# A change to a kernel

A Trainium2 kernel in raw Bass. Each change is traced through the code before it is run; then its result is given, and at the end why.

## The inputs

The reference program's inputs, by name, type and shape:

~~~text
x: float32 [3125, 16]
src: int32 [100000]
dst: int32 [100000]
edge_attr_16: float32 [100000, 16]
edge_attr_8: float32 [100000, 8]
edge_type_8: int32 [100000]
node_vec1: float32 [3125, 1]
L0_gnn_W1: float32 [16, 256]
L0_gnn_b1: float32 [256]
L0_gnn_W2: float32 [256, 256]
L0_gnn_b2: float32 [256]
L0_gnn_root: float32 [16, 16]
L0_gnn_bias: float32 [16]
L0_gnn_gamma: float32 [16]
L0_gnn_beta: float32 [16]
L1_gnn_W_msg_tp: float32 [16, 8, 16]
L1_gnn_W_msg_lin: float32 [16, 16]
L1_gnn_W_upd_tp: float32 [16, 16, 16]
L1_gnn_W_upd_lin: float32 [16, 16]
L2_gnn_W1: float32 [8, 16, 16]
L2_gnn_root1: float32 [16, 16]
L2_gnn_b1: float32 [16]
L2_gnn_W2: float32 [8, 16, 16]
L2_gnn_root2: float32 [16, 16]
L2_gnn_b2: float32 [16]
~~~

## The kernel

This version passes the check below. Parts that the changes do not touch are left out, as marked.

~~~python
import numpy as np
import concourse.bass as bass
from concourse import mybir
from contextlib import ExitStack
ALU = mybir.AluOpType
ACT = mybir.ActivationFunctionType
AX = mybir.AxisListType
F32 = mybir.dt.float32
BF16 = mybir.dt.bfloat16
F16 = mybir.dt.float16
I32 = mybir.dt.int32
N_NODES, F, RELATIONS = 3125, 16, 8
EP, T = 125, 8
E = 100000
# ... lines 15 to 20 stand in the diff
GROUPS = LOCAL // LO
SLOTS = NP * LOCAL
HI = SLOTS // LO
FULL = N_NODES // LOCAL
REST = N_NODES - FULL * LOCAL
HID = F * F
PART = 3 * F
W = LO * F
SRC, DST, SRC_KEY, SRC_HI, SRC_LO, DST_HI, DST_LO, DST_KEY, TYPE, FIELDS = range(10)
EPS = 1e-5
def build(nc, A, out):
    with ExitStack() as ctx:
        def sb(name, shape, dt=F32):
            return ctx.enter_context(nc.sbuf_tensor(name, shape, dt))
        def sem(name):
            return ctx.enter_context(nc.semaphore(name))
        events = {}
        def ev(name):
            if name not in events:
                events[name] = sem(name)
            return events[name]
        meta_d = nc.dram_tensor("edge_fields", [EP, CHUNKS, FIELDS * T], I32).ap()
        table0 = nc.dram_tensor("table_l0", [SLOTS, 2 * F], F32).ap()
# ... lines 44 to 50 stand in the diff
        count_key = sb("count_key", [EP, LO * RELATIONS])
        valid = sb("valid", [NP, LOCAL])
        part_of_row = sb("part_of_row", [128, 3])
# ... lines 54 to 64 left out
        bd["msg"] = sb("bd_msg", [128, LO, RELATIONS * F])
# ... lines 66 to 72 left out
        t0 = sb("t0", [NP, LOCAL, F])
        t1 = sb("t1", [NP, LOCAL, F])
# ... lines 75 to 84 left out
        degT = sb("degT", [LO, NP, GROUPS])
        in_scale = sb("in_scale", [NP, LOCAL])
        out_scale = sb("out_scale", [NP, LOCAL])
# ... lines 88 to 94 stand in the diff
        typ = sb("types", [EP, TILES], I32)
# ... lines 96 to 101 stand in the diff
        ea_rest = sb("ea_rest", [EP, T, F])
        ea_rest2 = sb("ea_rest2", [EP, T, F])
        ea8 = sb("ea8", [EP, 2, T, RELATIONS])
        stack = sb("stack", [EP, 2, T, 8, F], BF16)
# ... lines 106 to 116 stand in the diff
        parts = sb("parts", [EP, 2, T, PART], BF16)
        is_lo = sb("is_lo", [EP, 2, T, LO])
        is_type = sb("is_type", [EP, T, RELATIONS])
# ... lines 120 to 122 left out
        one_hot = sb("one_hot", [EP, 2, T, HI], BF16)
# ... lines 124 to 127 left out
        acc = ctx.enter_context(nc.psum_tensor("acc", [128, HI], F32))
        counts = ctx.enter_context(nc.psum_tensor("counts", [128, HI], F32))
        eaT_ps = ctx.enter_context(nc.psum_tensor("eaT_ps", [128, T, EP + 1], BF16))
        bank = [ctx.enter_context(nc.psum_tensor(f"bank{i}", [128, 512], F32)) for i in range(5)]
        PHASES = ("l0", "l1", "l2a", "l2b", "l3")
        S = {}
        for ph in PHASES:
            S[ph] = {
                "rows_in": [sem(f"{ph}_rows_in{s}") for s in range(2)],
                "step": sem(f"{ph}_vector_step"),
            }
        fields_in = [sem(f"fields_in{s}") for s in range(2)]
        masked = sem("mask_ready")
        operands = sem("operands_ready")
        added = sem("chunk_added")
        def before(ph):
# ... lines 144 to 149 stand in the diff
        ea_split = sem("ea_rest_ready")
        ea_turned = sem("ea_transposed")
        eaT_ready = sem("eaT_ready")
        h1_made = sem("h1_made")
        h1_ready = sem("h1_relu_done")
        w_made = sem("edge_weights_made")
# ... lines 156 to 162 stand in the diff
        lo_field = {"l0": DST_LO, "l1": SRC_LO, "l2a": DST_LO, "l2b": DST_LO, "l3": DST_LO}
        ORDER = {
# ... lines 165 to 175 stand in the diff
            return not isinstance(chunk, int) or chunk >= n
        def all_chunks(eng, body, after_first=None):
            for s in range(2):
                body(s, 0, s)
            if after_first:
                after_first()
            with eng.Fori(1, PAIRS) as pair:
                for s in range(2):
                    body(2 * pair + s, pair, s)
        def pairs_of_ends(eng, body):
            for s in range(2):
                body(s, 0, s, False)
            with eng.Fori(1, PAIRS - 1) as pair:
                for s in range(2):
# ... lines 190 to 195 stand in the diff
        @block.sync
        def _(sp):
            sp.dma_start(src[:], A["src"].rearrange("(p t) -> p t", p=EP)).then_inc(ev("src_in"), 16)
            sp.dma_start(dst[:], A["dst"].rearrange("(p t) -> p t", p=EP)).then_inc(ev("dst_in"), 16)
            sp.dma_start(typ[:], A["edge_type_8"].rearrange("(p t) -> p t", p=EP)).then_inc(ev("type_in"), 16)
            sp.dma_start(valid[:], A["c_valid"]).then_inc(ev("consts_in"), 16)
            sp.dma_start(ident[:], A["c_ident"]).then_inc(ev("consts_in"), 16)
# ... lines 203 to 208 stand in the diff
            for k in range(8):
                sp.dma_start(w1[k * F:(k + 1) * F, :], A["L0_gnn_W1"]).then_inc(ev("w1_in"), 16)
            for a in range(2):
                sp.dma_start(b1[:, a:a + 1], A["L0_gnn_b1"][a * 128:(a + 1) * 128][:, None]).then_inc(ev("w1_in"), 16)
            sp.dma_start(w2[:], A["L0_gnn_W2"].rearrange("(a p) n -> p a n", a=2)).then_inc(ev("w2_in"), 16)
            for i, k in enumerate(("L0_gnn_bias", "L0_gnn_gamma", "L0_gnn_beta", "L2_gnn_b1", "L2_gnn_b2")):
                sp.dma_start(rows16[:, i, :], A[k][None, :].to_broadcast([NP, F])).then_inc(ev("rows16_in"), 16)
            sp.wait_ge(ev("diagonals_cleared"), len(bd))
            blocks = {"b2": A["L0_gnn_b2"].rearrange("(i o) -> i o", o=F), "root": A["L0_gnn_root"],
                      "lin": A["L1_gnn_W_msg_lin"], "upd_lin": A["L1_gnn_W_upd_lin"],
                      "root1": A["L2_gnn_root1"], "root2": A["L2_gnn_root2"]}
            for lo in range(LO):
                rows = slice(lo * F, (lo + 1) * F)
# ... lines 222 to 227 stand in the diff
                        sp.dma_start(bd[k][rows, rows], blocks[k]).then_inc(ev("diagonals_in"), 16)
                    sp.dma_start(bd["msg"][rows, lo, :],
                                 A["L1_gnn_W_msg_tp"].rearrange("i j h -> i (j h)")).then_inc(ev("diagonals_in"), 16)
                    sp.dma_start(bd["upd"][rows, lo, :].rearrange("h (i k) -> h i k", k=F),
                                 A["L1_gnn_W_upd_tp"].rearrange("i h k -> h i k")).then_inc(ev("diagonals_in"), 16)
                    for k, w in (("rel1", "L2_gnn_W1"), ("rel2", "L2_gnn_W2")):
                        sp.dma_start(bd[k][rows, lo, :, :], A[w].rearrange("r i o -> i r o")).then_inc(ev("diagonals_in"), 16)
            sp.wait_ge(ev("fields_made"), 1)
            sp.dma_start(meta_d.rearrange("p c (k t) -> p c k t", k=FIELDS), fields_all[:]).then_inc(ev("fields_stored"), 16)
# ... lines 237 to 242 stand in the diff
                        if later(chunk, 2):
                            sp.wait_ge(ea_split, 2 * (chunk - 2) + 1)
                        sp.dma_start(ea[:, s].rearrange("p t f -> p (t f)"),
                                     ea_d[:, bass.ds(chunk, 1), :].rearrange("p c n -> p (c n)")).then_inc(ea_in[s], 16)
                    if later(chunk, 2):
                        sp.wait_ge(S[ph]["step"], done(ph, FIELDS_READ[ph], chunk - 2))
                    sp.dma_start(fields[:, s].rearrange("p k t -> p (k t)"),
                                 meta_d[:, bass.ds(chunk, 1), :].rearrange("p c n -> p (c n)")).then_inc(fields_in[s], 16)
                    if ph == "l1":
                        sp.dma_start(ea8[:, s].rearrange("p t f -> p (t f)"),
                                     ea8_d[:, bass.ds(chunk, 1), :].rearrange("p c n -> p (c n)")).then_inc(ea8_in[s], 16)
                all_chunks(sp, body, later_weights if ph == "l0" else None)
            def store_table(ph, stage, where):
                sp.wait_ge(ev(f"{ph}_stage_ready"), 1)
                sp.dma_start(where, stage).then_inc(ev(f"{ph}_table_in"), 16)
            store_table("l0", stage0[:].rearrange("p l f -> p (l f)"), table0.rearrange("(p l) f -> p (l f)", p=NP))
            stream("l0")
            store_table("l1", stage1[:].rearrange("p l f -> p (l f)"), table1.rearrange("(p l) f -> p (l f)", p=NP))
# ... lines 261 to 269 stand in the diff
            sp.wait_ge(ev("stored"), 16 * len(as_nodes))
        @block.gpsimd
        def _(pool):
# ... lines 273 to 275 left out
            pool.memset(ones[:], 1.0).then_inc(ev("ones_set"), 1)
            def gathers(ph):
                pool.wait_ge(ev(f"{ph}_table_in"), 16)
# ... lines 279 to 290 stand in the diff
                        ).then_inc(S[ph]["rows_in"][s], 16)
                all_chunks(pool, body)
# ... lines 293 to 295 left out
        def _(pe):
            def add_chunk(ph, chunk, s, tiles=range(T), first=False, last=False):
                for t in tiles:
                    for k in range(3):
                        mm = pe.matmul(acc[:, :], stationary[:, s, k, t, :, :].rearrange("p a b -> p (a b)"),
                                       one_hot[:, s, t, :], start=first and t == 0 and k == 0,
                                       stop=last and t == T - 1 and k == 2)
                    if ph == "l0":
                        mm = pe.matmul(counts[0:LO * RELATIONS, :], key_mask[:, s, t, :], one_hot[:, s, t, :],
                                       start=first and t == 0, stop=last and t == T - 1)
                    if ph == "l1":
                        mm = pe.matmul(counts[0:LO, :], lo_bf[:, s, t, :], one_hot[:, s, t, :],
                                       start=first and t == 0, stop=last and t == T - 1)
                if T - 1 in tiles:
                    mm.then_inc(added, 1)
            def turn_h(name):
                pe.wait_ge(ev(f"{name}_h"), 1)
                for c in range(GROUPS):
                    mm = pe.transpose(bank[0][:, c * NP:(c + 1) * NP], h[:, c * LO:(c + 1) * LO, :].rearrange("p l f -> p (l f)"),
# ... lines 315 to 317 left out
            def times(name, into, w):
                for c in range(GROUPS):
                    mm = pe.matmul(into[0:NP, c * W:(c + 1) * W], hT[:, c, :], bd[w][:, :], start=True, stop=True)
                mm.then_inc(ev(name), 1)
            def wide(name, w):
                flat = bd[w][:].rearrange("p a b c -> p (a b c)") if len(bd[w].shape) == 4 else bd[w][:].rearrange("p a b -> p (a b)")
# ... lines 324 to 328 left out
            def turn_back(ph, source=None, ready=None):
                pe.wait_ge(ev(ready or f"{ph}_aggT"), 1)
# ... lines 331 to 337 stand in the diff
            times("l0_root_made", bank[2], "root")
            pe.wait_ge(ev("w1_stacked"), 1)
# ... lines 340 to 345 left out
            def turn_ea(chunk, s):
# ... lines 347 to 349 left out
                for t in range(T):
                    mm = pe.transpose(eaT_ps[:, t, 0:EP],
# ... lines 352 to 361 left out
            def edge_weights(chunk):
                pe.wait_ge(h1_ready, 4 * chunk + 4)
                for q in range(T // 2):
                    if q >= 2 or later(chunk, 1):
                        pe.wait_ge(w_used, 4 * chunk + q - 1)
                    for j in range(2):
                        t = 2 * q + j
                        for half in range(2):
                            mm = pe.matmul(bank[2 + q % 2][0:EP, j * HID:(j + 1) * HID],
# ... lines 371 to 373 left out
            def l0(chunk, pair, s, last):
# ... lines 375 to 401 left out
            KW = LO * RELATIONS
            for c in range(GROUPS):
# ... lines 404 to 410 stand in the diff
                    pe.wait_ge(operands, before(ph) + chunk + 1)
                    add_chunk(ph, chunk, s, first=isinstance(chunk, int) and chunk == 0)
                all_chunks(pe, body)
                pe.wait_ge(ev("zeros_set"), 1)
                mm = pe.matmul(acc[:, :], zero_stationary, zero_moving, start=False, stop=True)
# ... lines 416 to 421 stand in the diff
                      start=True, stop=True).then_inc(ev("l1_lin"), 1)
            pe.wait_ge(ev("degT_ready"), 1)
            for c in range(GROUPS):
                mm = pe.transpose(bank[4][0:NP, c * LO:(c + 1) * LO], degT[:, :, c], ident[0:LO, 0:LO])
            mm.then_inc(ev("deg_turned"), 1)
# ... lines 427 to 435 left out
            times("u_lin", bank[1], "upd_lin")
            for k in ("1", "2"):
                ph = "l2" + "ab"[int(k) - 1]
# ... lines 439 to 447 stand in the diff
            def masks(ph, chunk, s):
                act.wait_ge(S[ph]["step"], done(ph, "is_lo", chunk))
                if later(chunk, 2):
                    act.wait_ge(operands, before(ph) + chunk - 1)
                if ph == "l1":
                    if later(chunk, 2):
                        act.wait_ge(added, before(ph) + chunk - 1)
                    act.copy(lo_bf[:, s], is_lo[:, s])
                act.copy(mask[:, s].rearrange("p t a f -> p (t a) f"),
                         is_lo[:, s].rearrange("p t a -> p (t a)")[:, :, None].to_broadcast([EP, T * LO, F])
                         ).then_inc(masked, 1)
# ... lines 459 to 466 left out
            def relation_rows(name, stage):
                for i in range(2 * GROUPS):
                    act.wait_ge(ev(f"{name}_wide"), i + 1)
                    source = bank[2 + i % 2][0:NP, :]
                    if name == "l1":
                        ins = act.copy(stage[:, 4 * i:4 * i + 4, 0:RELATIONS * F],
                                       source.rearrange("p (a b) -> p a b", a=4))
                    else:
# ... lines 475 to 480 stand in the diff
                if k == 0:
                    act.wait_ge(ea_in[s], 16 * (pair + 1))
                    if later(chunk, 2):
# ... lines 484 to 486 left out
                source = (ea[:, s], ea_rest[:], ea_rest2[:])[k]
# ... lines 488 to 492 left out
            def l0(chunk, pair, s, last):
# ... lines 494 to 513 left out
            def l1(chunk, pair, s):
# ... lines 515 to 522 left out
            act.mul(aggT[:].rearrange("p a b -> p (a b)"), bank[0][:, 0:HI],
                    float(1.0 / np.float32(np.sqrt(F)))).then_inc(ev("l1_aggT"), 1)
            act.wait_ge(ev("u_raw"), 1)
            act.activation(h[:], t0[:], ACT.Silu, scale=float(1.0 / np.float32(np.sqrt(F * F)))).then_inc(ev("u_h"), 1)
# ... lines 527 to 542 stand in the diff
            count = [0]
            def link(ins, event=None):
                if event:
                    ins.then_inc(ev(event), 1)
                    dve.wait_ge(ev(event), 1)
                    return
                count[0] += 1
                ins.then_inc(chained, 1)
                dve.wait_ge(chained, count[0])
            def over(v, n=F):
                return v[:, :, None].to_broadcast([NP, LOCAL, n])
# ... lines 554 to 570 left out
            def flat(t):
                return t[:].rearrange("p l f -> p (l f)")
# ... lines 573 to 586 left out
                dve.tensor_copy(field(lo).bitcast(F32), by_chunk(work2))
            link(dve.tensor_scalar(work[:], work2[:], 3, None, ALU.logical_shift_left))
            link(dve.tensor_tensor(work2[:], work[:], typ[:], ALU.bitwise_or))
# ... lines 590 to 598 stand in the diff
            dve.wait_ge(ev("w1_in"), 160)
            link(dve.tensor_copy(w1_hi[:], w1[:]))
            link(dve.tensor_tensor(w1_rest[:], w1[:], w1_hi[:], ALU.subtract))
# ... lines 602 to 611 left out
            def scalar_field(s, k, t):
                return fields[:, s, k, t:t + 1].bitcast(F32)
# ... lines 614 to 617 left out
            class Steps:
                def __init__(self, ph, chunk, s):
                    self.ph, self.chunk, self.s = ph, chunk, s
                def mark(self, ins):
                    ins.then_inc(S[self.ph]["step"], 1)
                def wait(self, name):
                    dve.wait_ge(S[self.ph]["step"], done(self.ph, name, self.chunk))
            def one_hots(ph, s, tiles):
                for t in tiles:
                    dve.tensor_scalar(one_hot[:, s, t, :], count_hi[:, :], scalar_field(s, hi_field[ph], t), None, ALU.is_equal)
# ... lines 628 to 630 left out
            def split(st, source, between):
                s = st.s
                st.mark(dve.tensor_copy(parts[:, s, :, 0:F], source))
                between(0)
                st.wait("hi")
                st.mark(dve.tensor_tensor(rest[:], source, parts[:, s, :, 0:F], ALU.subtract))
                between(1)
                st.wait("rest")
                st.mark(dve.tensor_copy(parts[:, s, :, F:2 * F], rest[:]))
                between(2)
                st.wait("mid")
                st.mark(dve.tensor_tensor(parts[:, s, :, 2 * F:3 * F], rest[:], parts[:, s, :, F:2 * F], ALU.subtract))
                between(3)
            def to_stationary(ph, chunk, s, source, ready=None):
                dve.wait_ge(masked, before(ph) + chunk + 1)
                for k in range(3):
                    if k == 2 and ready:
                        ready()
                    ins = dve.tensor_tensor(stationary[:, s, k], mask[:, s],
                                            source[:, s, :, k * F:(k + 1) * F][:, :, None, :].to_broadcast([EP, T, LO, F]), ALU.mult)
                ins.then_inc(operands, 1)
# ... lines 652 to 658 left out
                st = Steps("l0", chunk, s)
# ... lines 660 to 725 left out
            dve.wait_ge(ev("l1_wide_read"), 2 * GROUPS)
            link(dve.tensor_copy(stat[:, 0:1], stage1[:, 0, 0:1]), "l1_stage_ready")
            def l1(chunk, pair, s):
                st = Steps("l1", chunk, s)
                dve.wait_ge(fields_in[s], fields_in_by("l1", pair))
                slot_free("l1", chunk)
# ... lines 732 to 744 stand in the diff
                st.mark(dve.tensor_tensor(is_type[:], is_type[:], gathered1[:, s, :, RELATIONS * F:], ALU.mult))
                one_hots("l1", s, (3,))
                st.wait("weighed")
# ... lines 748 to 756 left out
            for i in range(4 * GROUPS):
# ... lines 758 to 762 left out
                ins = dve.tensor_reduce(t0[:, 2 * i:2 * i + 2, :], gated[:, i % 2].rearrange("p l i k -> p l k i"), AX.X, ALU.add)
# ... lines 764 to 767 left out
            link(dve.tensor_scalar(flat(t1), bank[1][0:NP, :], float(1.0 / np.float32(np.sqrt(F))), None, ALU.mult))
            link(dve.tensor_tensor(x[:], rooted[:], t1[:], ALU.add))
            layernorm("ln2", signal="l2a_h")
# ... lines 771 to 778 stand in the diff
                link(dve.tensor_copy(stat[:, 0:1], stage2[:, 0:1]), f"{ph}_stage_ready")
                def l2(chunk, pair, s):
                    st = Steps(ph, chunk, s)
                    dve.wait_ge(fields_in[s], fields_in_by(ph, pair))
# ... lines 783 to 797 stand in the diff
                if k == "a":
                    link(dve.tensor_scalar(h[:], t0[:], 0.0, None, ALU.max), "l2b_h")
# ... lines 800 to 802 left out
            link(dve.tensor_reduce(stat[:], t1[:], AX.X, ALU.add), "exp_sum")
            dve.wait_ge(ev("log_done"), 1)
# ... lines 805 to 826 stand in the diff
            link(dve.tensor_tensor(t1[:], t0[:], x[:], ALU.add), "result_ready")
_INS = ["x", "src", "dst", "edge_attr_16", "edge_attr_8", "edge_type_8",
# ... lines 829 to 831 left out
def constants():
    part = np.arange(128)[:, None] // F % 3 == np.arange(3)[None, :]
    return {
        "c_valid": (np.arange(SLOTS) < N_NODES).reshape(NP, LOCAL).astype(np.float32),
        "c_ident": np.eye(128, dtype=np.float32),
# ... lines 837 to 842 stand in the diff
    from concourse.bass_utils import run_bass_kernel_spmd as _run
    nc = _bacc.Bacc("TRN2", target_bir_lowering=False, num_devices=1)
# ... lines 845 to 853 left out
~~~

## The check

Each version is built for the chip and then run in the instruction-level simulator with its race detector on. The run must end, and the outputs must be finite and agree with the reference within bounds. A version can fail by a data race, a semaphore race, a deadlock, NaN or inf, wrong values, a read of memory that it has not written, or a refusal by the build. The simulator fills memory that was never written with NaN and refuses most reads of bytes that still belong to an earlier tile.

## Change 1, to the kernel above

~~~diff
--- before.py
+++ after.py
@@ -15,6 +15,9 @@
 TILES = E // EP
 CHUNKS = TILES // T
 PAIRS = CHUNKS // 2
+NEAR = 2
+FAR = T - NEAR
+NEARS = 2 * NEAR
 LO = 8
 LOCAL = 32
 NP = -(-N_NODES // LOCAL)
@@ -44,7 +47,8 @@
         table1 = nc.dram_tensor("table_l1", [SLOTS, RELATIONS * F + RELATIONS], F32).ap()
         table2 = {"a": nc.dram_tensor("table_l2a", [SLOTS * RELATIONS, F], F32).ap(),
                   "b": nc.dram_tensor("table_l2b", [SLOTS * RELATIONS, F], F32).ap()}
-        table3 = nc.dram_tensor("table_l3", [SLOTS, PART], BF16).ap()
+        table3 = nc.dram_tensor("table_l3", [SLOTS, F], F32).ap()
+        near_hi_d = nc.dram_tensor("near_src_hi", [CHUNKS, NEAR * EP], F16).ap()
         ident = sb("ident", [128, 128])
         ident16 = sb("ident16", [128, 128], BF16)
         count_hi = sb("count_hi", [EP, HI], F16)
@@ -88,7 +92,7 @@
         stage0 = sb("stage0", [NP, LOCAL, 2 * F])
         stage1 = sb("stage1", [NP, LOCAL, RELATIONS * F + RELATIONS])
         stage2 = stage1[:].rearrange("p l f -> p (l f)")[:, 0:LOCAL * RELATIONS * F]
-        stage3 = sb("stage3", [NP, LOCAL, PART], BF16)
+        node_parts = sb("node_parts", [NP, 3, GROUPS, W], BF16)
         gated = sb("gated", [NP, 2, 2, F, F])
         src = sb("src_rows", [EP, TILES], I32)
         dst = sb("dst_rows", [EP, TILES], I32)
@@ -96,6 +100,14 @@
         work = sb("work", [EP, TILES], I32)
         work2 = sb("work2", [EP, TILES], I32)
         fields_all = sb("fields_all", [EP, CHUNKS, FIELDS, T], I32)
+        reused = fields_all[:].rearrange("p c k t -> p (c k t)").bitcast(F32)
+        used = [0]
+        def reuse(*shape):
+            size = int(np.prod(shape))
+            at, used[0] = used[0], used[0] + size
+            assert used[0] <= TILES * FIELDS
+            names = " ".join("abcd"[:len(shape)])
+            return reused[:, at:at + size].rearrange(f"p ({names}) -> p {names}", **dict(zip("abcd", shape)))
         fields = sb("fields", [EP, 2, FIELDS, T], I32)
         edge_norm = sb("edge_norm", [EP, TILES])
         ea = sb("ea", [EP, 2, T, F])
@@ -106,11 +118,25 @@
         eaT = sb("eaT", [128, T * EP], BF16)
         h1T = sb("h1T", [128, 2, T * EP])
         gathered0 = sb("gathered0", [EP, 2, T, 2 * F])
-        gathered1 = sb("gathered1", [EP, 2, T, RELATIONS * F + RELATIONS])
+        gathered1 = reuse(2, T, RELATIONS * F + RELATIONS)
         gathered2 = sb("gathered2", [EP, 2, T, F])
-        gathered3 = sb("gathered3", [EP, 2, T, PART], BF16)
+        near_hi_rows = sb("near_hi_rows", [CHUNKS, NEAR * EP], F16)
+        near_hi = sb("near_hi", [NP, NEARS * EP], F16)
+        near_lo = sb("near_lo", [EP, CHUNKS, NEAR])
+        near_type = sb("near_type", [EP, CHUNKS, NEAR])
+        near_one_hot = sb("near_one_hot", [NP, GROUPS, NEARS * EP], BF16)
+        near_is_lo = sb("near_is_lo", [EP, NEARS, LO])
+        near_is_type = sb("near_is_type", [EP, NEARS, RELATIONS])
+        near_mask = sb("near_mask", [EP, NEARS, LO, F], BF16)
+        near_picked = reused[:, TILES * FIELDS - NEARS * W:].rearrange("p (t a f) -> p t a f", t=NEARS, a=LO)
+        near_row = sb("near_row", [EP, NEARS, F])
+        near_outer = reused[:, TILES * FIELDS - 2 * NEARS * W:TILES * FIELDS - NEARS * W].rearrange(
+            "p (t r f) -> p t r f", t=NEARS, r=RELATIONS)
+        near_outerT = sb("near_outerT", [128, NEARS * EP])
+        relations = sb("relation_weights", [RELATIONS * F, 2, F])
+        node_hi = sb("node_hi", [NP, GROUPS])
         product = sb("product", [EP, 2, 2, F, F])
-        product1 = sb("product1", [EP, T, RELATIONS * F])
+        product1 = reuse(T, RELATIONS * F)
         msg = sb("msg", [EP, 2, T, F])
         raw = sb("raw", [EP, 2, T, F])
         rest = sb("rest", [EP, T, F])
@@ -144,6 +170,21 @@
             return CHUNKS * PHASES.index(ph)
         def fields_in_by(ph, pair):
             return 16 * (before(ph) // 2 + pair + 1)
+        near_hi_in = sem("near_hi_in")
+        near_hot = sem("near_one_hots_ready")
+        near_los = sem("near_lo_ready")
+        near_masked = sem("near_mask_ready")
+        near_gathered = sem("near_rows_in_psum")
+        near_multiplied = sem("near_rows_masked")
+        near_summed = sem("near_rows_ready")
+        near_outers = sem("near_outer_ready")
+        near_turned = sem("near_outer_transposed")
+        near_copied = sem("near_outerT_ready")
+        near_done = sem("near_messages_ready")
+        def tiles_in(ph):
+            return T if ph in ("l0", "l1") else FAR
+        def pairs_before(ph):
+            return PAIRS * ("l2a", "l2b", "l3").index(ph)
         ea_in = [sem(f"ea_in{s}") for s in range(2)]
         ea8_in = [sem(f"ea8_in{s}") for s in range(2)]
         ea_copied = sem("ea_parts_copied")
@@ -156,7 +197,7 @@
         w_used = sem("edge_weights_used")
         products_summed = sem("products_summed")
         silu_ready = sem("silu_ready")
-        gathered = {"l0": gathered0, "l1": gathered1, "l2a": gathered2, "l2b": gathered2, "l3": gathered3}
+        gathered = {"l0": gathered0, "l1": gathered1, "l2a": gathered2, "l2b": gathered2, "l3": gathered2}
         table = {"l0": table0, "l1": table1, "l2a": table2["a"], "l2b": table2["b"], "l3": table3}
         row_field = {"l0": SRC, "l1": DST, "l2a": SRC_KEY, "l2b": SRC_KEY, "l3": SRC}
         hi_field = {"l0": DST_HI, "l1": SRC_HI, "l2a": DST_HI, "l2b": DST_HI, "l3": DST_HI}
@@ -165,11 +206,11 @@
             "l0": ("is_lo", "msg", "hi", "rest", "mid", "low", "fields_read"),
             "l1": ("is_lo", "raw", "typed", "weighed", "rows_read", "hi", "rest", "mid", "low"),
             "l2a": ("is_lo", "msg", "hi", "rest", "mid", "low"),
-            "l3": ("is_lo", "rows_read"),
+            "l3": ("is_lo", "near", "hi", "rest", "mid", "low"),
         }
         ORDER["l2b"] = ORDER["l2a"]
-        FIELDS_READ = {"l0": "fields_read", "l1": "hi", "l2a": "low", "l2b": "low", "l3": "rows_read"}
-        ROWS_READ = {"l0": "msg", "l1": "rows_read", "l2a": "msg", "l2b": "msg", "l3": None}
+        FIELDS_READ = {"l0": "fields_read", "l1": "hi", "l2a": "low", "l2b": "low", "l3": "low"}
+        ROWS_READ = {"l0": "msg", "l1": "rows_read", "l2a": "msg", "l2b": "msg", "l3": "low"}
         def done(ph, name, chunk):
             return chunk * len(ORDER[ph]) + ORDER[ph].index(name) + 1
         def later(chunk, n):
@@ -190,6 +231,12 @@
                     body(2 * pair + s, pair, s, False)
             for s in range(2):
                 body(CHUNKS - 2 + s, PAIRS - 1, s, s == 1)
+        def near_pairs(eng, body):
+            body(0, True, True)
+            with eng.Fori(1, PAIRS - 2) as pair:
+                body(pair, True, True)
+            body(PAIRS - 2, True, False)
+            body(PAIRS - 1, False, False)
         as_nodes = [(slice(0, FULL), slice(0, LOCAL), slice(0, FULL * LOCAL)),
                     (slice(FULL, NP), slice(0, REST), slice(FULL * LOCAL, N_NODES))]
         block = ctx.enter_context(nc.Block())
@@ -203,6 +250,7 @@
             sp.dma_start(count_hi[:], A["c_hi"]).then_inc(ev("consts_in"), 16)
             sp.dma_start(count_key[:], A["c_key"]).then_inc(ev("consts_in"), 16)
             sp.dma_start(part_of_row[:], A["c_part"]).then_inc(ev("consts_in"), 16)
+            sp.dma_start(node_hi[:], A["c_node_hi"]).then_inc(ev("consts_in"), 16)
             sp.wait_ge(ev("x_cleared"), 1)
             for p, l, n in as_nodes:
                 sp.dma_start(x[p, l, :], A["x"][n].rearrange("(p l) f -> p l f", l=l.stop)).then_inc(ev("x_in"), 16)
@@ -222,6 +270,10 @@
                 for k in ("b2", "root"):
                     sp.dma_start(bd[k][rows, rows], blocks[k]).then_inc(ev("l0_diagonals_in"), 16)
             def later_weights():
+                for i in range(2):
+                    sp.dma_start(relations[:, i, :], A[f"L2_gnn_W{i + 1}"].rearrange("r i o -> (r i) o")).then_inc(ev("diagonals_in"), 16)
+                sp.wait_ge(ev("near_hi_turned"), 1)
+                sp.dma_start(near_hi_d, near_hi_rows[:]).then_inc(ev("near_hi_stored"), 16)
                 for lo in range(LO):
                     rows = slice(lo * F, (lo + 1) * F)
                     for k in ("lin", "upd_lin", "root1", "root2"):
@@ -237,6 +289,28 @@
             sp.wait_ge(ev("fields_stored"), 16)
             ea_d = A["edge_attr_16"].rearrange("(p c t) f -> p c (t f)", p=EP, t=T)
             ea8_d = A["edge_attr_8"].rearrange("(p c t) f -> p c (t f)", p=EP, t=T)
+            def load_near_hi(ph, pair):
+                if later(pair, 1) or ph != "l2a":
+                    sp.wait_ge(near_hot, pairs_before(ph) + pair)
+                sp.dma_start(near_hi[:],
+                             near_hi_d.rearrange("(a b) n -> a (b n)", b=2)[bass.ds(pair, 1), :].to_broadcast([NP, NEARS * EP])
+                             ).then_inc(near_hi_in, 16)
+            def stream_near(ph):
+                if ph == "l2a":
+                    sp.wait_ge(ev("near_hi_stored"), 16)
+                load_near_hi(ph, 0)
+                def body(pair, ahead1, ahead2):
+                    for s in range(2):
+                        chunk = 2 * pair + s
+                        if later(chunk, 2):
+                            sp.wait_ge(S[ph]["step"], done(ph, FIELDS_READ[ph], chunk - 2))
+                        sp.dma_start(fields[:, s].rearrange("p k t -> p (k t)"),
+                                     meta_d[:, bass.ds(chunk, 1), :].rearrange("p c n -> p (c n)")).then_inc(fields_in[s], 16)
+                        if s == 0 and isinstance(pair, int) and pair == 0:
+                            load_near_hi(ph, 1)
+                        if s == 1 and ahead2:
+                            load_near_hi(ph, pair + 2)
+                near_pairs(sp, body)
             def stream(ph):
                 def body(chunk, pair, s):
                     if ph == "l0":
@@ -261,9 +335,9 @@
             stream("l1")
             for k in ("a", "b"):
                 store_table("l2" + k, stage2, table2[k].rearrange("(p l) f -> p (l f)", p=NP))
-                stream("l2" + k)
-            store_table("l3", stage3[:].rearrange("p l f -> p (l f)"), table3.rearrange("(p l) f -> p (l f)", p=NP))
-            stream("l3")
+                stream_near("l2" + k)
+            store_table("l3", t0[:].rearrange("p l f -> p (l f)"), table3.rearrange("(p l) f -> p (l f)", p=NP))
+            stream_near("l3")
             sp.wait_ge(ev("result_ready"), 1)
             for p, l, n in as_nodes:
                 sp.dma_start(out[n].rearrange("(p l) f -> p l f", l=l.stop), t1[p, l, :]).then_inc(ev("stored"), 16)
@@ -279,12 +353,9 @@
                 def body(chunk, pair, s):
                     pool.wait_ge(fields_in[s], fields_in_by(ph, pair))
                     if later(chunk, 2):
-                        if ROWS_READ[ph]:
-                            pool.wait_ge(S[ph]["step"], done(ph, ROWS_READ[ph], chunk - 2))
-                        else:
-                            pool.wait_ge(operands, before(ph) + chunk - 1)
+                        pool.wait_ge(S[ph]["step"], done(ph, ROWS_READ[ph], chunk - 2))
                     pool.sem_inc(ev("chunks_begun"), 1)
-                    for t in range(T):
+                    for t in range(tiles_in(ph)):
                         pool.indirect_dma_start(
                             out=gathered[ph][:, s, t, :], in_=table[ph], out_offset=None,
                             in_offset=bass.IndirectOffsetOnAxis(ap=fields[:, s, row_field[ph], t:t + 1], axis=0),
@@ -331,7 +402,12 @@
                 for c in range(GROUPS):
                     mm = pe.transpose(bank[1][0:NP, c * W:(c + 1) * W], (source or aggT)[:, :, c], ident[:, :])
                 mm.then_inc(ev(f"{ph}_agg"), 1)
-            pe.wait_ge(ev("consts_in"), 80)
+            pe.wait_ge(ev("consts_in"), 96)
+            pe.wait_ge(ev("fields_made"), 1)
+            for j in range(NEAR):
+                mm = pe.transpose(bank[4][0:CHUNKS, j * EP:(j + 1) * EP],
+                                  fields_all[:, :, SRC_HI, FAR + j].bitcast(F32), ident[0:EP, 0:EP])
+            mm.then_inc(ev("near_hi_in_psum"), 1)
             turn_h("l0")
             pe.wait_ge(ev("l0_diagonals_in"), 16 * 2 * LO)
             times("l0_b2_made", bank[1], "b2")
@@ -404,7 +480,7 @@
                 mm = pe.transpose(bank[4][0:NP, c * KW:(c + 1) * KW], cntT[:, :, c], ident[0:KW, 0:KW])
             mm.then_inc(ev("cnt_turned"), 1)
             turn_h("l1")
-            pe.wait_ge(ev("diagonals_in"), 16 * 8 * LO)
+            pe.wait_ge(ev("diagonals_in"), 16 * (8 * LO + 2))
             wide("l1", "msg")
             def sum_only(ph):
                 def body(chunk, pair, s):
@@ -416,6 +492,45 @@
                 if ph == "l1":
                     mm = pe.matmul(counts[0:LO, :], zero_stationary[:, 0:LO], zero_moving, start=False, stop=True)
                 mm.then_inc(ev(f"{ph}_summed"), 1)
+            def near_rows(ph, pair):
+                pe.wait_ge(near_hot, pairs_before(ph) + pair + 1)
+                for t in range(NEARS):
+                    for c in range(GROUPS):
+                        for k in range(3):
+                            mm = pe.matmul(bank[0][0:EP, t * W:(t + 1) * W], near_one_hot[:, c, t * EP:(t + 1) * EP],
+                                           node_parts[:, k, c, :], start=c == 0 and k == 0, stop=c == GROUPS - 1 and k == 2)
+                mm.then_inc(near_gathered, 1)
+            def near_turn(ph, pair):
+                pe.wait_ge(near_outers, pairs_before(ph) + pair + 1)
+                for t in range(NEARS):
+                    mm = pe.transpose(bank[1][:, t * EP:(t + 1) * EP], near_outer[:, t, :, :].rearrange("p r f -> p (r f)"),
+                                      ident[0:EP, 0:EP])
+                mm.then_inc(near_turned, 1)
+            def near_messages(ph, pair):
+                pe.wait_ge(near_copied, pairs_before(ph) + pair + 1)
+                for t in range(NEARS):
+                    mm = pe.matmul(bank[4][0:EP, t * F:(t + 1) * F], near_outerT[:, t * EP:(t + 1) * EP],
+                                   relations[:, "ab".index(ph[2]), :], start=True, stop=True)
+                mm.then_inc(near_done, 1)
+            def sum_near(ph):
+                pe.wait_ge(ev(f"{ph}_parts_ready"), 1)
+                near_rows(ph, 0)
+                if ph != "l3":
+                    near_turn(ph, 0)
+                    near_messages(ph, 0)
+                near_rows(ph, 1)
+                def body(pair, ahead1, ahead2):
+                    pe.wait_ge(operands, before(ph) + 2 * pair + 1)
+                    add_chunk(ph, 2 * pair, 0, first=isinstance(pair, int) and pair == 0)
+                    if ahead1 and ph != "l3":
+                        near_turn(ph, pair + 1)
+                    if ahead2:
+                        near_rows(ph, pair + 2)
+                    if ahead1 and ph != "l3":
+                        near_messages(ph, pair + 1)
+                    pe.wait_ge(operands, before(ph) + 2 * pair + 2)
+                    add_chunk(ph, 2 * pair + 1, 1, last=not ahead1)
+                near_pairs(pe, body)
             sum_only("l1")
             pe.wait_ge(ev("l1_sT"), 1)
             pe.matmul(bank[0][:, 0:HI], bd["lin"][:, :], sT[:].rearrange("p a b -> p (a b)"),
@@ -439,9 +554,9 @@
                 turn_h(ph)
                 times(f"{ph}_root_made", bank[1], "root" + k)
                 wide(ph, "rel" + k)
-                sum_only(ph)
+                sum_near(ph)
                 turn_back(ph)
-            sum_only("l3")
+            sum_near("l3")
             turn_back("l3")
         @block.scalar
         def _(act):
@@ -475,6 +590,8 @@
                         ins = act.copy(stage[:, 512 * i:512 * (i + 1)], source)
                     ins.then_inc(ev(f"{name}_wide_read"), 1)
             standard("ln0")
+            act.wait_ge(ev("near_hi_in_psum"), 1)
+            act.copy(near_hi_rows[:], bank[4][0:CHUNKS, 0:NEAR * EP]).then_inc(ev("near_hi_turned"), 1)
             turned("l0")
             act.wait_ge(ev("w1_in"), 160)
             def spread(chunk, pair, s, k):
@@ -527,16 +644,37 @@
             turned("u")
             standard("ln2")
             standard("out_degree")
+            def near_masks(ph, pair):
+                act.wait_ge(near_los, pairs_before(ph) + pair + 1)
+                act.copy(near_mask[:].rearrange("p t a f -> p (t a) f"),
+                         near_is_lo[:].rearrange("p t a -> p (t a)")[:, :, None].to_broadcast([EP, NEARS * LO, F])
+                         ).then_inc(near_masked, 1)
+            def near_copy(ph, pair):
+                act.wait_ge(near_turned, pairs_before(ph) + pair + 1)
+                act.copy(near_outerT[:], bank[1][:, 0:NEARS * EP]).then_inc(near_copied, 1)
+            def masks_and_near(ph):
+                near_masks(ph, 0)
+                if ph != "l3":
+                    near_copy(ph, 0)
+                near_masks(ph, 1)
+                def body(pair, ahead1, ahead2):
+                    masks(ph, 2 * pair, 0)
+                    if ahead2:
+                        near_masks(ph, pair + 2)
+                    masks(ph, 2 * pair + 1, 1)
+                    if ahead1 and ph != "l3":
+                        near_copy(ph, pair + 1)
+                near_pairs(act, body)
             for ph in ("l2a", "l2b"):
                 turned(ph)
                 relation_rows(ph, stage2)
-                all_chunks(act, lambda chunk, pair, s: masks(ph, chunk, s))
+                masks_and_near(ph)
             act.wait_ge(ev("shifted"), 1)
             act.activation(t1[:], t0[:], ACT.Exp).then_inc(ev("exp_done"), 1)
             act.wait_ge(ev("exp_sum"), 1)
             act.activation(stat2[:], stat[:], ACT.Ln).then_inc(ev("log_done"), 1)
             standard("ln3")
-            all_chunks(act, lambda chunk, pair, s: masks("l3", chunk, s))
+            masks_and_near("l3")
         @block.vector
         def _(dve):
             chained = sem("vector_chain")
@@ -590,9 +728,11 @@
             dve.tensor_copy(field(DST_KEY).bitcast(F32), by_chunk(work2))
             link(dve.tensor_scalar(work[:], src[:], 3, None, ALU.logical_shift_left))
             link(dve.tensor_tensor(field(SRC_KEY), by_chunk(work), by_chunk(typ), ALU.bitwise_or), "fields_made")
+            dve.tensor_copy(near_lo[:], fields_all[:, :, SRC_LO, FAR:T].bitcast(F32))
+            dve.tensor_copy(near_type[:], fields_all[:, :, TYPE, FAR:T].bitcast(F32))
             dve.memset(zeros[:], 0.0).then_inc(ev("zeros_set"), 1)
             dve.memset(spare[:], 0.0).then_inc(ev("spare_set"), 1)
-            dve.wait_ge(ev("consts_in"), 80)
+            dve.wait_ge(ev("consts_in"), 96)
             link(dve.tensor_copy(ident16[:], ident[:]), "ident16_made")
             dve.wait_ge(ev("x_in"), 32)
             layernorm("ln0", signal="l0_h")
@@ -732,13 +872,13 @@
                 st.mark(matches(is_lo[:, s], count_lo, s, SRC_LO, LO))
                 dve.wait_ge(S["l1"]["rows_in"][s], 16 * T * (pair + 1))
                 dve.wait_ge(ea8_in[s], 16 * (pair + 1))
-                dve.tensor_tensor(product1[:].rearrange("p t (j h) -> p t j h", h=F),
+                dve.tensor_tensor(product1.rearrange("p t (j h) -> p t j h", h=F),
                                   gathered1[:, s, :, 0:RELATIONS * F].rearrange("p t (j h) -> p t j h", h=F),
                                   ea8[:, s][:, :, :, None].to_broadcast([EP, T, RELATIONS, F]), ALU.mult
                                   ).then_inc(ev("l1_products"), 1)
                 one_hots("l1", s, (0, 1))
                 dve.wait_ge(ev("l1_products"), chunk + 1)
-                st.mark(dve.tensor_reduce(raw[:, s], product1[:].rearrange("p t (j h) -> p t h j", h=F), AX.X, ALU.add))
+                st.mark(dve.tensor_reduce(raw[:, s], product1.rearrange("p t (j h) -> p t h j", h=F), AX.X, ALU.add))
                 st.mark(matches(is_type[:], count_lo, s, TYPE, RELATIONS))
                 one_hots("l1", s, (2,))
                 st.wait("typed")
@@ -771,8 +911,52 @@
             dve.wait_ge(ev("deg_turned"), 1)
             link(dve.tensor_copy(stat[:], bank[4][0:NP, 0:LOCAL]))
             inverse_root("out_degree", out_scale)
+            def split_nodes(source, event):
+                part = [node_parts[:, k].rearrange("p c w -> p (c w)") for k in range(3)]
+                link(dve.tensor_copy(part[0], flat(source)))
+                link(dve.tensor_tensor(flat(t1), flat(source), part[0], ALU.subtract))
+                link(dve.tensor_copy(part[1], flat(t1)))
+                link(dve.tensor_tensor(part[2], flat(t1), part[1], ALU.subtract), event)
+            def near_matches(into, what, pair):
+                number = what[:].rearrange("p c j -> p (c j)")[:, bass.ds(pair * NEARS, NEARS)]
+                return dve.tensor_tensor(into, count_key[:, None, 0:LO].to_broadcast([EP, NEARS, LO]),
+                                         number[:, :, None].to_broadcast([EP, NEARS, LO]), ALU.is_equal)
+            def near_begin(ph, pair):
+                near_matches(near_is_lo[:], near_lo, pair).then_inc(near_los, 1)
+                dve.wait_ge(near_hi_in, 16 * (pairs_before(ph) + pair + 1))
+                for c in range(GROUPS):
+                    ins = dve.tensor_scalar(near_one_hot[:, c, :], near_hi[:, :], node_hi[:, c:c + 1], None, ALU.is_equal)
+                ins.then_inc(near_hot, 1)
+            def near_finish(ph, pair):
+                n = pairs_before(ph) + pair + 1
+                if ph != "l3":
+                    near_matches(near_is_type[:], near_type, pair)
+                dve.wait_ge(near_gathered, n)
+                dve.wait_ge(near_masked, n)
+                dve.tensor_tensor(near_picked.rearrange("p t a f -> p (t a f)"), bank[0][0:EP, 0:NEARS * W],
+                                  near_mask[:].rearrange("p t a f -> p (t a f)"), ALU.mult).then_inc(near_multiplied, 1)
+                dve.wait_ge(near_multiplied, n)
+                dve.tensor_reduce(near_row[:], near_picked.rearrange("p t a f -> p t f a"), AX.X, ALU.add).then_inc(near_summed, 1)
+                if ph != "l3":
+                    dve.wait_ge(near_summed, n)
+                    dve.tensor_tensor(near_outer, near_row[:, :, None, :].to_broadcast([EP, NEARS, RELATIONS, F]),
+                                      near_is_type[:, :, :, None].to_broadcast([EP, NEARS, RELATIONS, F]),
+                                      ALU.mult).then_inc(near_outers, 1)
+            def with_near(ph, chunk_body):
+                near_begin(ph, 0)
+                near_finish(ph, 0)
+                near_begin(ph, 1)
+                def body(pair, ahead1, ahead2):
+                    chunk_body(2 * pair, pair, 0)
+                    if ahead1:
+                        near_finish(ph, pair + 1)
+                    if ahead2:
+                        near_begin(ph, pair + 2)
+                    chunk_body(2 * pair + 1, pair, 1)
+                near_pairs(dve, body)
             for k, bias in (("a", B1), ("b", B2)):
                 ph = "l2" + k
+                split_nodes(h, f"{ph}_parts_ready")
                 dve.wait_ge(ev(f"{ph}_root_made"), 1)
                 link(dve.tensor_tensor(rooted[:], bank[1][0:NP, :].rearrange("p (l f) -> p l f", f=F), row(bias), ALU.add))
                 dve.wait_ge(ev(f"{ph}_wide_read"), 2 * GROUPS)
@@ -783,15 +967,19 @@
                     slot_free(ph, chunk)
                     st.mark(matches(is_lo[:, s], count_lo, s, DST_LO, LO))
                     one_hots(ph, s, (0,))
-                    dve.wait_ge(S[ph]["rows_in"][s], 16 * T * (pair + 1))
-                    st.mark(dve.tensor_tensor(msg[:, s], gathered2[:, s],
-                                              edge_norm[:, bass.ds(chunk * T, T)][:, :, None].to_broadcast([EP, T, F]), ALU.mult))
+                    dve.wait_ge(near_done, pairs_before(ph) + pair + 1)
+                    dve.tensor_tensor(msg[:, s, FAR:T, :],
+                                      bank[4][0:EP, s * NEAR * F:(s + 1) * NEAR * F].rearrange("p (t f) -> p t f", t=NEAR),
+                                      edge_norm[:, bass.ds(chunk * T + FAR, NEAR)][:, :, None].to_broadcast([EP, NEAR, F]), ALU.mult)
+                    dve.wait_ge(S[ph]["rows_in"][s], 16 * FAR * (pair + 1))
+                    st.mark(dve.tensor_tensor(msg[:, s, 0:FAR, :], gathered2[:, s, 0:FAR, :],
+                                              edge_norm[:, bass.ds(chunk * T, FAR)][:, :, None].to_broadcast([EP, FAR, F]), ALU.mult))
                     one_hots(ph, s, (1,))
                     st.wait("msg")
                     split(st, msg[:, s], lambda k: one_hots(ph, s, ((2, 3), (4, 5), (6, 7), ())[k]))
                     to_stationary(ph, chunk, s, parts, lambda: st.wait("low"))
-                all_chunks(dve, l2)
-                dve.wait_ge(ev(f"{ph}_summed"), 1)
+                with_near(ph, l2)
+                dve.wait_ge(added, before(ph) + CHUNKS)
                 link(dve.tensor_copy(aggT[:].rearrange("p a b -> p (a b)"), acc[:, :]), f"{ph}_aggT")
                 dve.wait_ge(ev(f"{ph}_agg"), 1)
                 link(dve.tensor_tensor(flat(t0), bank[1][0:NP, :], flat(rooted), ALU.add))
@@ -805,22 +993,22 @@
             link(dve.tensor_tensor(t1[:], t0[:], over(stat2), ALU.subtract))
             link(dve.tensor_tensor(x[:], x[:], t1[:], ALU.add))
             layernorm("ln3")
-            link(dve.tensor_tensor(t0[:], h[:], over(out_scale), ALU.mult))
-            link(dve.tensor_copy(stage3[:, :, 0:F], t0[:]))
-            link(dve.tensor_tensor(t1[:], t0[:], stage3[:, :, 0:F], ALU.subtract))
-            link(dve.tensor_copy(stage3[:, :, F:2 * F], t1[:]))
-            link(dve.tensor_tensor(stage3[:, :, 2 * F:], t1[:], stage3[:, :, F:2 * F], ALU.subtract), "l3_stage_ready")
+            link(dve.tensor_tensor(t0[:], h[:], over(out_scale), ALU.mult), "l3_stage_ready")
+            split_nodes(t0, "l3_parts_ready")
             def l3(chunk, pair, s):
                 st = Steps("l3", chunk, s)
                 dve.wait_ge(fields_in[s], fields_in_by("l3", pair))
                 slot_free("l3", chunk)
                 st.mark(matches(is_lo[:, s], count_lo, s, DST_LO, LO))
-                one_hots("l3", s, range(T - 1))
-                dve.wait_ge(S["l3"]["rows_in"][s], 16 * T * (pair + 1))
-                st.mark(dve.tensor_scalar(one_hot[:, s, T - 1, :], count_hi[:, :], scalar_field(s, DST_HI, T - 1), None, ALU.is_equal))
-                to_stationary("l3", chunk, s, gathered3)
-            all_chunks(dve, l3)
-            dve.wait_ge(ev("l3_summed"), 1)
+                dve.wait_ge(near_summed, pairs_before("l3") + pair + 1)
+                st.mark(dve.tensor_copy(gathered2[:, s, FAR:T, :], near_row[:, s * NEAR:(s + 1) * NEAR, :]))
+                one_hots("l3", s, (0, 1))
+                dve.wait_ge(S["l3"]["rows_in"][s], 16 * FAR * (pair + 1))
+                st.wait("near")
+                split(st, gathered2[:, s], lambda k: one_hots("l3", s, ((2, 3), (4, 5), (6, 7), ())[k]))
+                to_stationary("l3", chunk, s, parts, lambda: st.wait("low"))
+            with_near("l3", l3)
+            dve.wait_ge(added, before("l3") + CHUNKS)
             link(dve.tensor_copy(aggT[:].rearrange("p a b -> p (a b)"), acc[:, :]), "l3_aggT")
             dve.wait_ge(ev("l3_agg"), 1)
             link(dve.tensor_tensor(t0[:], bank[1][0:NP, :].rearrange("p (l f) -> p l f", f=F), over(in_scale), ALU.mult))
@@ -837,6 +1025,7 @@
         "c_hi": np.tile(np.arange(HI, dtype=np.float16), (EP, 1)),
         "c_key": np.tile(np.arange(LO * RELATIONS, dtype=np.float32), (EP, 1)),
         "c_part": part.astype(np.float32),
+        "c_node_hi": np.arange(HI, dtype=np.float32).reshape(NP, GROUPS),
     }
 def kernel(**inputs):
     import concourse.bacc as _bacc
~~~

### Trace

1. Inventory of the diff, in order.
- Constants NEAR=2, FAR=6, NEARS=4.
- `table3` becomes F32 `[SLOTS, F]`; `near_hi_d` is new.
- `stage3` gives way to `node_parts`.
- `reused` views `fields_all` as F32. `gathered1`, `product1`, `near_picked` and `near_outer` lie in it.
- New SBUF buffers: `near_hi_rows`, `near_hi`, `near_lo`, `near_type`, `near_one_hot`, `near_is_lo`, `near_is_type`, `near_mask`, `near_row`, `near_outerT`, `relations`, `node_hi`.
- Eleven new semaphores, `near_hi_in` to `near_done`. ORDER for l3 grows to six steps.
- Sync: `load_near_hi`, `stream_near`, two more `diagonals_in` DMAs and one more `consts_in` DMA.
- Pool: six gathers per chunk in l2 and l3.
- PE: `near_rows` (bank 0), `near_turn` (bank 1), `near_messages` (bank 4), `sum_near`.
- ACT: `near_masks`, `near_copy`, `masks_and_near`.
- DVE: `split_nodes`, `near_begin`, `near_finish`, `with_near`, new l2 and l3 bodies.

2. Sizes. EP=125, TILES=800, CHUNKS=100, PAIRS=50, NP=98, GROUPS=4, HI=392, W=128. `reused` has 8000 words: `gathered1` takes 2·8·136=2176 and `product1` 1024, so 0..3199. `near_outer` is 6976..7487 and `near_picked` 7488..7999, all disjoint. Removed SBUF is 8704+4096+1536+3072 bytes. Added is about 3072+500+1000+1600+4000+256+1024+256+2000+128+16, which is less. Bank 0 takes 4·128=512 columns, bank 1 takes 500 and bank 4 takes 64 (250 for the early transpose). Each fits 2 KiB.

3. Counts. `consts_in` rises from 80 to 96 for one added DMA. `diagonals_in`: per lo, four diagonals, msg, upd and two rel make 8, plus 2 for `relations`, which matches `16 * (8 * LO + 2)`. `rows_in` per pair becomes `16 * FAR`, with `range(tiles_in(ph))` = 6.

4. Could aliasing over `fields_all` clobber it before its readers finish? They are the DMA to `meta_d` (`fields_stored` waited on by sync), the PE transposes (before `near_hi_in_psum`, then the ACT copy, then `turned("l0")`) and the DVE copies into `near_lo`/`near_type`. The first writer is Pool's l1 gather behind `l1_table_in`, after all of l0, so the l0 chain closes it.

5. Index meaning. Row c of `near_hi_d` holds j·125+p. A pair joins two rows, so tile t=2s+j, as `near_lo` gives with `bass.ds(pair * NEARS, NEARS)` over (c j). `c_node_hi[p,c]`=4p+c, and slot 32p+8c+lo has hi 4p+c, so `node_parts[:, k, c, :]` is the right row set. Three BF16 parts restore the fp32 value.

6. `near_hi` is single. Load pair n waits `near_hot` ≥ n, meaning `near_begin(n-1)` has finished reading it. DVE waits 16·(n+1). Only one load is in flight, so the count is unambiguous, and l2b pair 0 waits for 50.

7. `near_one_hot`, `near_is_lo`, `near_mask` and bank 0: `near_begin(pair+2)` follows `near_finish(pair+1)`, which waits on `near_gathered` and `near_masked` for pair+1 and then on `near_multiplied`. Bank 0 is rewritten only after `near_hot` from that later `near_begin`. These are ordered.

8. `near_outer`: `near_finish(pair+1)` rewrites it after `chunk_body(2*pair)`, which in l2 waited `near_done` ≥ pair+1, so `near_turn(pair)` has completed. Bank 1: `near_turn(pair+1)` comes after `near_messages(pair)`, which waited `near_copied`. `near_outerT` is rewritten only after `near_turned` for pair+1, and by the Trainium skill's TensorE page matmuls complete in program order, so the messages of pair have read it.

9. Bank 4 in l2: does anything hold `near_messages(pair+1)` until both chunks of pair have read bank 4? Take l2a, pair 0. The DVE order is `near_begin(0)`, `near_finish(0)`, `near_begin(1)`, l2 chunk 0 (reads columns 0..31), `near_finish(1)` (`near_outers`=2), `near_begin(2)`, then l2 chunk 1. Chunk 1 marks is_lo, does `one_hots(ph, s, (0,))`, waits `near_done` ≥ 1 (long satisfied), and reads `bank[4][0:EP, 32:64]`.
PE runs `add_chunk` 0, `near_turn(1)` on `near_outers` ≥ 2, `near_rows(2)` on `near_hot` ≥ 3, then `near_messages(1)` on `near_copied` ≥ 2, which writes bank 4 columns 0..63. Only afterwards comes `pe.wait_ge(operands, before(ph) + 2 * pair + 2)`.

10. Can the ACT path close it? `near_copy(ph, 1)` follows `masks(ph, 1, 1)`, whose wait is `done(ph, "is_lo", 1)`. That mark precedes DVE's bank 4 read. Its other wait, on `operands`, applies only to later chunks and names chunk-1, two chunks back in count. So ACT may finish the mask, run `near_copy(1)` and release PE while DVE has still not read columns 32..63. The first event proving the read is chunk 1's "msg" mark, and nothing before `near_messages(1)` waits for it. Because the mask copy is long, DVE usually reads first, but that is timing alone. At pair 25 the pattern is the same: PE writes pair 26 while chunk 51 reads. At pair 49 `ahead1` is False and there is no write. The PE write and the DVE read share one bank and the same quadrants, which the PSUM page of the Trainium skill calls a collision if simultaneous.

11. `near_row` in l3: it is single, and `near_finish(pair+1)` reduces into all four tiles before `chunk_body(2*pair+1)`. Chunk 1 of l3 then copies `near_row[:, 2:4]`, with `near_summed` ≥ 101 already met, and gets the rows of chunk 3. Every odd chunk except chunk 99 is wrong by 2 of 8 tiles. Taken in program order this is finite and wrong, but it comes two phases later than step 9.

12. Progress. PE for pair needs `near_hot` pair+3, given after DVE chunk 2·pair. DVE `near_finish(pair+1)` needs `near_rows(pair+1)`, issued in the previous trip. Sync's load pair+2 needs `near_begin(pair+1)`, also earlier. No cycle appears. `dve.wait_ge(added, before(ph) + CHUNKS)` is met by the last chunk.

13. Remaining reuse: `t0` is stored to `table3` and rewritten only after l3 gathers have used the table. `node_parts` is rewritten after the last `near_gathered`. `slot_free` is among left-out lines and touches neither fault, since printed PE and ACT order decides step 9.

14. Forecast: the unordered bank 4 accesses exist in every run from l2a pair 0 onward and should be reported by the race detector first. The `near_row` overwrite in l3 would be a second fault if the run got that far. The expected failure is a data race.

Verdict before the run: it fails with a data race (chance of passing: 3 in 100).

### Result

The version failed with a data race.

~~~text
PsumBankConflict: PSUM bank conflict (core 0): PE WRITE(bank4) and the earlier DVE READ(bank4) both use PSUM bank 7, partitions 0-31, and nothing orders them: the earlier instruction is DVE instruction #5073 and engine PE is only synchronized with DVE instructions through #5071.
Prior Instruction I-4623 : DVE TensorTensor wait:S[near_messages_ready]>=1 out=[dt.float32@msg_set+224:[[256, 125], [1, 32]]] in=[dt.float32@bank4_set+32:[[512, 125], [1, 32]], dt.float32@edge_norm_set+14:[[800, 125], [1, 2], [0, 16]]] op=AluOpType.mult 
Current Instruction I-2018 :  PE Matmult wait:S[near_outerT_ready]>=2 out=[dt.float32@bank4_set:[[512, 125], [1, 16]]] in=[dt.float32@relation_weights_set:[[32, 128], [1, 16]], dt.float32@near_outerT_set:[[500, 128], [1, 125]]] start_tensor_calc=True stop_tensor_calc=True tile_size=(128, 128) tile_position=(0, 0) 
~~~

## Trying a fix

Steps 9 and 10 found it: PE's bank4 write, waiting `near_outerT_ready` >= 2, is `near_messages(1)`; DVE #5073 reads from column 32, chunk 1; PE knows only #5071. The write must follow chunk 1's `operands`. Step 11's `near_row` needs an odd-chunk copy.

~~~diff
--- before.py
+++ after.py
@@ -131,4 +131,5 @@
         near_picked = reused[:, TILES * FIELDS - NEARS * W:].rearrange("p (t a f) -> p t a f", t=NEARS, a=LO)
         near_row = sb("near_row", [EP, NEARS, F])
+        near_row_odd = sb("near_row_odd", [EP, NEAR, F])
         near_outer = reused[:, TILES * FIELDS - 2 * NEARS * W:TILES * FIELDS - NEARS * W].rearrange(
             "p (t r f) -> p t r f", t=NEARS, r=RELATIONS)
@@ -527,7 +528,7 @@
                     if ahead2:
                         near_rows(ph, pair + 2)
+                    pe.wait_ge(operands, before(ph) + 2 * pair + 2)
                     if ahead1 and ph != "l3":
                         near_messages(ph, pair + 1)
-                    pe.wait_ge(operands, before(ph) + 2 * pair + 2)
                     add_chunk(ph, 2 * pair + 1, 1, last=not ahead1)
                 near_pairs(pe, body)
@@ -1002,5 +1003,7 @@
                 st.mark(matches(is_lo[:, s], count_lo, s, DST_LO, LO))
                 dve.wait_ge(near_summed, pairs_before("l3") + pair + 1)
-                st.mark(dve.tensor_copy(gathered2[:, s, FAR:T, :], near_row[:, s * NEAR:(s + 1) * NEAR, :]))
+                if s == 0:
+                    dve.tensor_copy(near_row_odd[:], near_row[:, NEAR:NEARS, :])
+                st.mark(dve.tensor_copy(gathered2[:, s, FAR:T, :], near_row_odd[:] if s else near_row[:, 0:NEAR, :]))
                 one_hots("l3", s, (0, 1))
                 dve.wait_ge(S["l3"]["rows_in"][s], 16 * FAR * (pair + 1))
~~~

Chunk 2*pair+1 raises `operands` after its bank 4 read, so the moved write is ordered. DVE first needs that write in chunk 2*pair+2, so no cycle forms. In l3, `near_row_odd` is filled before `near_finish(pair+1)`, and the even chunk's "near" wait covers the copy. It costs 128 bytes per partition, less than step 2's saving. Mark counts stay. The remaining risk is a fault in l2b or l3, neither of which has run yet. Chance of passing: 84 in 100.

The patched version passed the check.

The run confirms that the reported conflict is gone and that the outputs agree with the reference within bounds; the patched version was not run on a chip. The patch cures both faults. The `near_row_odd` hunk was not tested alone. It gives up `near_messages(pair+1)` running beside the later steps of chunk 2*pair+1. A PE wait on that chunk's "msg" mark would have kept more of that overlap.

## Why change 1 failed

The deciding rule is in the PSUM page of the Trainium skill: two engines on one bank × quadrant need ordering, even at disjoint columns. Before the change `l2` took all eight tiles from `gathered2`, which has a slot per `s`, and read no bank 4.

The second fault needs no second engine: program order on DVE is enough to overwrite a single `near_row` before its last reader. In l3, `gathered3` had two slots as well.

On a chip. If the two overlap in time, the chip raises `PSUM_COLLISION` and readers mostly get wrong data. A chip could also read pair 1's messages for pair 0.

The trace in hindsight. The forecast was right. Steps 9 and 10 decided it, naming the read, the write and the missing wait. Step 2 is false at "`reused` has 8000 words": `range(10)` gives `FIELDS` = 9, so it has 800·9 = 7200. `near_outer` is therefore 6176..6687 and `near_picked` 6688..7199, still disjoint from 0..3199.

Step 10's remark that DVE "usually reads first" was a guess about timing. Step 13 set aside the left-out `slot_free`. Step 11's second fault was not shown by a run, since the check of change 1 stopped in l2a. The printed code confirms it: on DVE, `near_finish(pair+1)` stands before the odd chunk's copy.

To carry over. When a single buffer or PSUM bank serves two chunk bodies and the next pair's producer is started between them, check that the producer comes after the second body's read, by its wait chain on another engine or, on the same one (here DVE), by program order with a wait or an explicit drain between them. The consumer's own wait, already met for the pair, does not hold the producer back.
